# A change to a kernel

A Trainium2 kernel in raw Bass. Each change is traced through the code before it is run; then its result is given, and at the end why.

## The kernel

This version passes the check below. Parts that the changes do not touch are left out, as marked.

~~~python
import math
from contextlib import ExitStack
import concourse.bass as bass
from concourse import mybir
F32 = mybir.dt.float32
F32R = mybir.dt.float32r
ALU = mybir.AluOpType
ACT = mybir.ActivationFunctionType
AX = mybir.AxisListType
P = 128
EPS_LN = 1e-5
EPS_RMS0 = 1e-8
# ... lines 13 to 15 left out
BANK = 512
def sandwich_kernel(nc, t, out):
    B, SEQ, D = t["x"].shape
    TOK = B * SEQ
    NT = TOK // P
    NC = TOK // BANK
    TPC = BANK // P
    KT = SEQ // P
    H0, DH0 = t["l0_wv"].shape[0], 64
    H1, DH1 = t["l1_w"].shape[0], 128
    DV1 = 2 * DH1
    NE = t["ffn0_w1"].shape[1]
    NR = NE - 1
    HID = t["ffn0_w1"].shape[2]
    HT = HID // P
    SLOTS = B * KT
    assert D == P and B == 2 and KT == 8 and SEQ == 2 * BANK and HT == 4
    ctx = ExitStack()
    with ctx:
        def sem(name):
            return ctx.enter_context(nc.semaphore(name))
        def sb_in(scope):
            used = [0]
            def buffer(name, shape, dt=F32):
# ... lines 40 to 48 left out
                used[0] += size
                return scope.enter_context(nc.sbuf_tensor(name, shape, dt))
# ... lines 51 to 59 stand in the diff
        ps_m = ctx.enter_context(nc.psum_tensor("ps_m", [P, BANK], F32))
        sb = sb_in(ctx)
        X = sb("X", [P, NT, D])
        ident = sb("ident", [P, P])
# ... lines 64 to 67 left out
        mv = sb("mv", [P, 4, TPC, 2])
        rstd = sb("rstd", [P, 4, TPC])
        xhat = sb("xhat", [P, TPC, D])
# ... lines 71 to 74 left out
        Y = sb("Y", [P, NT, D])
        Yflat = Y[:, :, :].rearrange("p t d -> p (t d)")
        scope = ExitStack()
        sb = sb_in(scope)
# ... lines 79 to 83 left out
        a0_wv_lo = sb("a0_wv_lo", [P, 2 * DH0], F32R)
# ... lines 85 to 95 stand in the diff
        a0_o2 = [sb(f"a0_o2{i}", [P, BANK]) for i in range(2)]
        a0_wo = [sb(f"a0_wo{j}", [P, D]) for j in range(2)]
# ... lines 98 to 117 stand in the diff
        f0_rank = sb("f0_rank", [P, NR])
        f0_prob = sb("f0_prob", [P, NT, NR])
        f0_left = sb("f0_left", [P, NT, NR])
        f0_tmp = sb("f0_tmp", [P, NT, NR])
        f0_tmp2 = sb("f0_tmp2", [P, NT, NR])
        f0_one = [sb(f"f0_one{i}", [P, NT, NR]) for i in range(2)]
# ... lines 124 to 130 stand in the diff
        WC = 4 * DH1 + DV1
        PAIR = 2 * P
        RING = 8
        a1_q = [None, [sb(f"a1_q1{m}", [P, 2, SEQ], F32R) for m in range(2)]]
# ... lines 135 to 139 left out
        a1_atl = [sb(f"a1_atl{i}", [P, KT, PAIR], F32R) for i in range(2)]
# ... lines 141 to 146 stand in the diff
        a1_am_hi = sb("a1_am_hi", [P, 2 * P], F32R)
# ... lines 148 to 150 left out
        a1_wo_raw = sb("a1_wo_raw", [P, 2, D])
# ... lines 152 to 160 left out
        a1_c = sb("a1_c", [P, RING])
# ... lines 162 to 174 stand in the diff
        f1_a = [sb(f"f1_a{i}", [P, BANK]) for i in range(2)]
        f1_f = [sb(f"f1_f{i}", [P, BANK]) for i in range(4)]
# ... lines 177 to 183 stand in the diff
        f1_w12 = f1_w[:, 0:2 * HID].rearrange("p (w n) -> p w n", w=2)
        f1_wh = f1_w[:, 2 * HID:2 * HID + 2 * HT * HID].rearrange("p (w k n) -> p w k n", w=2, k=HT)
# ... lines 186 to 191 stand in the diff
            "a0_out_added", "a0_split_lo", "a0_split_in", "a0_o_out", "a0_out_in", "a0_p_normed", "a0_pt_lo",
            "a0_turned", "a0_pv", "a0_w_lo", "a0_wv_loaded", "a0_exped", "a0_scores", "a0_wo_loaded",
# ... lines 194 to 201 stand in the diff
            "a1_scores", "a1_negmaxed", "a1_exped", "a1_rsummed", "a1_c_ready", "a1_p2_scaled", "a1_combined",
            "a1_turned", "a1_pt_hi", "a1_pt_lo", "a1_pv", "a1_z_hi", "a1_z_lo", "a1_zp", "a1_squared",
            "a1_rms_eps", "a1_rms_power", "a1_rms_ready", "a1_added",
            "f1_loaded", "f1_w_ready", "f1_gelued", "f1_pre", "f1_split", "f1_hidden", "f1_y_out", "f1_down",
# ... lines 206 to 211 stand in the diff
        def row(ap, h):
# ... lines 213 to 220 left out
        class Count:
# ... lines 222 to 226 left out
            def enter(self, i, per_round):
                self.start, self.per_round = self.base + self.n, per_round
                self.base, self.n = self.start + i * per_round, 0
            def leave(self, rounds):
                assert self.n == self.per_round, self.n
                self.base, self.n = self.start + rounds * self.per_round, 0
        dve_steps = Count()
        pool_steps = Count()
        NORM_IN = 0
        NORM_A0 = NORM_IN + NC
        NORM_F0 = NORM_A0 + 2 * NC
        NORM_A1 = NORM_F0 + 2 * NC
        NORM_F1 = NORM_A1 + 2 * NC
        def norm_stats(dve, n, par, src):
            for i in range(TPC):
                ins = dve.bn_stats(stats[:, par, i, :], src(i))
            ins.then_inc(S["dve_step"], 1)
            dve.wait_ge(S["dve_step"], dve_steps.next())
            dve.sem_inc(S["waited"], 1)
            for i in range(TPC):
                ins = dve.bn_aggr(mv[:, par, i, :], stats[:, par, i, :])
            ins.then_inc(S["norm_var"], 1)
# ... lines 249 to 257 left out
            pool.sem_inc(S["waited"], 1)
            return pool.tensor_tensor(dst, dst, minus_half[:, 0:dst.shape[-1]], ALU.pow)
        def norm_rstd(pool, n, par):
            pool.wait_ge(S["norm_var"], n + 1)
            pool.sem_inc(S["waited"], 1)
            pool_rsqrt(pool, rstd[:, par, :], mv[:, par, :, 1], EPS_LN).then_inc(S["norm_rstd"], 1)
        def norm_rstd_rms(pool, n, par):
            pool.wait_ge(S["norm_var"], n + 1)
            pool.sem_inc(S["waited"], 1)
# ... lines 267 to 269 left out
            pool.sem_inc(S["waited"], 1)
            pool.tensor_tensor(rstd[:, par, :], rstd[:, par, :], minus_half[:, 0:TPC], ALU.pow)\
                .then_inc(S["norm_rstd"], 1)
        def add_and_norm(dve, n, c, src, dst):
            norm_stats(dve, n, 0, src)
            norm_apply(dve, n, 0, src, lambda i: tile(xhat, i)).then_inc(S["dve_step"], 1)
            dve.wait_ge(S["dve_step"], dve_steps.next())
            dve.sem_inc(S["waited"], 1)
            xc = X[:, bass.ds(c * TPC, TPC), :]
            dve.tensor_tensor(xc, xc, xhat[:, :, :], ALU.add).then_inc(S["dve_step"], 1)
            dve.wait_ge(S["dve_step"], dve_steps.next())
            dve.sem_inc(S["waited"], 1)
            x_tile = lambda i: X[:, bass.ds(c * TPC + i, 1), :]
            norm_stats(dve, n + 1, 1, x_tile)
            return norm_apply(dve, n + 1, 1, x_tile, dst)
        def norm_pair(dve, stage, n, c, src):
            for i in range(2):
                par = c + i
                x_tile = lambda k: tile(X, (c + i) * TPC + k)
# ... lines 289 to 295 left out
                elif stage == 2:
                    if i == 0:
                        dve.wait_ge(S["dve_step"], dve_steps.base + dve_steps.n)
                    xc = X[:, (c + i) * TPC:(c + i + 1) * TPC, :]
# ... lines 300 to 307 left out
        def tile(buf, i):
            return buf[:, bass.ds(i, 1), :]
        def bank_tile(bank, i):
            return bank[:, i * P:(i + 1) * P].rearrange("p (a n) -> p a n", a=1)
        TURN_IN, TURN_A0, TURN_F0, TURN_A1 = 0, NC, 2 * NC, 3 * NC
        def turn_pe(pe, k, c, src, bank=None):
# ... lines 314 to 357 left out
            pool.sem_inc(S["waited"], 1)
# ... lines 359 to 363 left out
            pool.sem_inc(S["waited"], 1)
# ... lines 365 to 408 left out
        def a0_pe_split(pe, piece, ps_m=ps_m):
# ... lines 410 to 504 left out
        def a0_act_split(act, count, piece, ps_m=ps_m):
# ... lines 506 to 514 left out
        def a0_dve_split(dve, count, piece, ps_m=ps_m):
# ... lines 516 to 618 left out
                pool.sem_inc(S["waited"], 1)
# ... lines 620 to 622 left out
                pool.sem_inc(S["waited"], 1)
# ... lines 624 to 630 left out
                pool.sem_inc(S["waited"], 1)
# ... lines 632 to 641 left out
                pool.sem_inc(S["waited"], 1)
# ... lines 643 to 645 left out
                pool.sem_inc(S["waited"], 1)
# ... lines 647 to 681 left out
            sp.sem_inc(S["waited"], 1)
# ... lines 683 to 710 left out
        def y0_norm(dve, stage, c):
            n = norm_a0(c, stage >= 3)
            x_tile = lambda k: tile(X, c * TPC + k)
            y_tile = lambda k: tile(Y, c * TPC + k)
            staged = lambda k: tile(xst[c % 2], k)
            xc = X[:, c * TPC:(c + 1) * TPC, :]
            if stage == 0:
                norm_stats(dve, n, c, y_tile)
            elif stage == 1:
                dve.wait_ge(S["x_turned"], TURN_A0 + max(c - 1, 0))
                norm_apply(dve, n, c, y_tile, staged).then_inc(S["dve_step"], 1)
                dve_steps.next()
            elif stage == 2:
                dve.wait_ge(S["dve_step"], dve_steps.base + dve_steps.n)
                dve.tensor_tensor(xc, xc, xst[c % 2][:, :, :], ALU.add).then_inc(S["dve_step"], 1)
                dve_steps.next()
            elif stage == 3:
                dve.wait_ge(S["dve_step"], dve_steps.base + dve_steps.n)
                norm_stats(dve, n, c, x_tile)
            else:
                norm_apply(dve, n, c, x_tile, staged).then_inc(S["xst_ready"], 1)
        def f0_turn_bank(c):
            return ps_t[:, c, :] if c < 2 else ps_o[:, :]
        def f0_pe_turn(pe, c):
            pe.wait_ge(S["xst_ready"], NC + c + 1)
            if c == 3:
                pe.wait_ge(S["x_hi"], TURN_A0 + 3)
# ... lines 738 to 744 stand in the diff
                .then_inc(S["f0_nT_ready"], 1)
            turn_act(act, TURN_A0 + c, c, f0_nw[:, 0:1], f0_turn_bank(c))
        def f0_dve_turn(dve, c):
            turn_dve(dve, TURN_A0 + c, c, f0_nT[c % 2][:, :])
        def f0_expert(pos):
            return (pos + NE - 1) % NE
        def f0_act_w1_hi(act, pos):
            e = f0_expert(pos)
            act.wait_ge(S["f0_w1_loaded"][e], 16)
            act.activation(f0_w1_hi[:, pos, :], f0_w1_raw[:, e, :], ACT.Copy).then_inc(S["f0_w1_hi_ready"], 1)
        def f0_pool_w1_lo(pool, pos):
# ... lines 756 to 764 stand in the diff
            ins.then_inc(S["f0_logits"], 1)
        def f0_act_probs(act, half):
            act.wait_ge(S["f0_logits"], 2 * half + 2)
            n = NT // 2
# ... lines 769 to 775 stand in the diff
            n = NT // 2
# ... lines 777 to 786 stand in the diff
                step(dve.tensor_reduce(f0_idx[:, t], f0_tmp2[:, t, :], AX.X, ALU.max))
                step(dve.tensor_tensor(f0_one[k][:, t, :], f0_tmp2[:, t, :], over_e(f0_idx), ALU.is_equal))
# ... lines 789 to 794 stand in the diff
            for k in range(2):
                step(dve.tensor_tensor(f0_top[k][:, t], f0_top[k][:, t], f0_idx[:, t], ALU.mult))
                step(dve.tensor_tensor(f0_one[k][:, t, :], f0_one[k][:, t, :], over_e(f0_top[k]), ALU.mult))
# ... lines 798 to 812 stand in the diff
                def up(pos):
                    if start:
                        pe.wait_ge(S["f0_w1_lo_ready"], pos + 1)
                    for ht in range(HT):
                        if pos == 0:
                            pe.wait_ge(S["f0_relued"], c * (NE * HT))
                        else:
                            pe.wait_ge(S["f0_relued"], from0(c * (NE * HT) + (HT * pos + ht - 3)))
                        bank = ps_s[:, ht // 2, ht % 2, :]
                        w = slice(ht * P, (ht + 1) * P)
                        pe.matmul(bank, f0_w1_hi[:, pos, w], xT_hi[:, x], start=True, stop=False)
                        pe.matmul(bank, f0_w1_hi[:, pos, w], xT_lo[:, x], start=False, stop=False)
# ... lines 825 to 852 stand in the diff
                                           ident[:, :])
# ... lines 854 to 863 stand in the diff
                        pe.wait_ge(S["a0_out_added"], 2 * H0)
                        f0_pe_logits(pe, 0)
# ... lines 866 to 872 stand in the diff
                        weights_turn()
                    if pos:
# ... lines 875 to 887 stand in the diff
        def f0_act(act):
            def chunk(c, start):
                for pos in range(NE):
# ... lines 891 to 899 stand in the diff
                        f0_act_w1_hi(act, pos + 2)
                    if start and pos == 1:
# ... lines 902 to 980 stand in the diff
                .then_inc(S["a1_lprod_ready"], 1)
# ... lines 982 to 985 left out
            xc = X[:, c * TPC:(c + 1) * TPC, :]
            step(dve.tensor_tensor(xc, xc, xhat[:, :, :], ALU.add))
            x_tile = lambda i: tile(X, c * TPC + i)
            norm_stats(dve, n + 1, 1, x_tile)
            turn_dve(dve, TURN_F0 + 1, 1, ps_t[:, 1, :])
            norm_apply(dve, n + 1, 1, x_tile, y_of(c)).then_inc(S["x1_ready"], 1)
# ... lines 992 to 995 left out
        def f0_pool(pool):
            norm_rstd_rms(pool, norm_a0(0, 1), 0)
            f0_pool_w1_lo(pool, 0)
# ... lines 999 to 1007 stand in the diff
                if pos == 5:
# ... lines 1009 to 1019 stand in the diff
        Q_PIECES = [(m, half) for m in range(2) for half in range(2)]
# ... lines 1021 to 1074 left out
        def a1_act_am(act, h, src):
            act.wait_ge(S["a1_am_in"], h + 1)
            act.activation(a1_am_hi[:, :], src[:, 0:2 * P], ACT.Copy, scale=DH1 ** -0.5).then_inc(S["a1_am_hi"], 1)
        def a1_dve_am(dve, h, src):
            dve.wait_ge(S["a1_am_hi"], h + 1)
            dve.scalar_tensor_tensor(out=a1_am_lo[:, :], in0=src[:, 0:2 * P], scalar=DH1 ** -0.5, in1=a1_am_hi[:, :],
                                     op0=ALU.mult, op1=ALU.subtract).then_inc(S["a1_am_lo"], 1)
        def a1_act_m(act, h, src):
            act.wait_ge(S["a1_m_in"], h + 1)
            act.activation(a1_mw_hi[:, 0:D], src[:, 0:D], ACT.Copy).then_inc(S["a1_m_hi"], 1)
        def a1_dve_m(dve, h, src):
            dve.wait_ge(S["a1_m_hi"], h + 1)
            dve.tensor_tensor(a1_mw_lo[:, 0:D], src[:, 0:D], a1_mw_hi[:, 0:D], ALU.subtract).then_inc(S["a1_m_lo"], 1)
        def a1_wo_scale(pool, h):
# ... lines 1089 to 1091 left out
            pool.sem_inc(S["waited"], 1)
            for j in range(2):
                ins = pool.tensor_scalar(a1_wo[:, j, :], a1_wo_raw[:, j, :], a1_rms[:, j:j + 1], 1.0 - LAMBDA_INIT,
                                         ALU.mult, ALU.mult)
# ... lines 1096 to 1101 stand in the diff
            pe.wait_ge(S["f0_added"], NC * NE)
            pe.wait_ge(S["a1_lprod_ready"], 1)
            pe.matmul(ps_o[:, 0:2 * H1], ones[:, :], a1_lprod[:, :, :], start=True, stop=True)\
                .then_inc(S["a1_lsum_in"], 1)
            def turn(c):
                pe.wait_ge(S["x1_ready"], c + 1)
# ... lines 1108 to 1115 left out
            pe.wait_ge(S["x_lo"], TURN_F0 + NC)
            pe.wait_ge(S["a1_lexped"], 1)
            pe.wait_ge(S["a1_xk_ready"], NC)
            def scores(g, s, m):
                b, q = s // KT, s % KT
                pe.wait_ge(S["a1_exped"], from0(2 * g + (m - 1)))
                qs = slice(q * P, (q + 1) * P)
                for half in range(2):
                    k = slice(b * SEQ + half * BANK, b * SEQ + (half + 1) * BANK)
                    dst = ps_s[:, m, half, :]
# ... lines 1126 to 1163 left out
            def turn_p(h, s, last):
                g = h * SLOTS + (s - LAG_TURN)
                src = a1_pr[a1_tile_of(s, LAG_TURN) % 4][0]
# ... lines 1167 to 1176 left out
            def weigh(h, s):
# ... lines 1178 to 1183 left out
                for kt in range(4 * odd, 4 * odd + 4):
                    dst = ps_o[:, 0:PAIR]
# ... lines 1186 to 1190 left out
            def project(h, s):
# ... lines 1192 to 1199 left out
                pe.wait_ge(S["a1_added"], from0(g))
                dst = ps_m[:, 0:D + DV1]
                pe.matmul(dst, a1_zh[:, zs], a1_mw_hi[:, :], start=True, stop=False)
                pe.matmul(dst, a1_zh[:, zs], a1_mw_lo[:, :], start=False, stop=False)
                pe.matmul(dst, a1_zl[:, zs], a1_mw_hi[:, :], start=False, stop=True).then_inc(S["a1_zp"], 1)
            def slot(h, s, first, last):
# ... lines 1206 to 1222 left out
            def body(h, first, last):
                for s in range(TAIL if last else SLOTS):
                    slot(h, s, first, last)
# ... lines 1226 to 1231 stand in the diff
            act.wait_ge(S["a1_lsum_in"], 1)
# ... lines 1233 to 1239 left out
            def softmax(g, s, m):
                act.wait_ge(S["a1_negmaxed"], 2 * g + (m + 1))
                act.wait_ge(S["a1_turned"], from0(2 * (g - 3)))
# ... lines 1243 to 1278 left out
            def slot(h, s, first, last):
# ... lines 1280 to 1296 left out
        def a1_dve(dve):
# ... lines 1298 to 1314 left out
                dve.sem_inc(S["waited"], 1)
# ... lines 1316 to 1345 left out
            def slot(h, s, first, last):
# ... lines 1347 to 1369 left out
        def a1_pool(pool):
# ... lines 1371 to 1385 left out
                pool.sem_inc(S["waited"], 1)
# ... lines 1387 to 1393 left out
            def rms(h, s):
# ... lines 1395 to 1399 left out
                pool.sem_inc(S["waited"], 1)
# ... lines 1401 to 1405 left out
                pool.tensor_tensor(r, r, a1_rsum[:, t % RING, 0:1], ALU.mult).then_inc(S["a1_rms_ready"], 1)
            def split_wv(h, first):
# ... lines 1408 to 1410 left out
                pool.sem_inc(S["waited"], 1)
                wv = a1_w_raw[:, 4 * DH1:4 * DH1 + DV1]
                pool.tensor_scalar(a1_mw_hi[:, D:D + DV1], wv, 1.0, 0.0, ALU.mult, ALU.add).then_inc(S["a1_wv_hi"], 1)
# ... lines 1414 to 1416 left out
            def slot(h, s, first, last):
# ... lines 1418 to 1432 left out
            def body(h, first, last):
# ... lines 1434 to 1446 stand in the diff
                sp.wait_ge(S["a1_wo_scaled"], h + 1)
                sp.dma_start(wo_raw, row(t["l1_wo"], h + 1)).then_inc(S["a1_wo_loaded"], 16)
                sp.wait_ge(S["a1_wv_split"], h + 1)
                sp.dma_start(a1_w_raw[:, :], row(t["l1_w"], h + 1)).then_inc(S["a1_w_loaded"], 16)
            heads(sp, H1, body)
# ... lines 1452 to 1454 left out
        def f1_weights(pool, part):
            n = f1_w.shape[1] // 6 + 1
            ws = slice(part * n, min((part + 1) * n, f1_w.shape[1]))
            if part == 0:
                pool.wait_ge(S["f1_loaded"], 32)
                pool.wait_ge(S["a1_pv"], (H1 - 1) * SLOTS // 2 + KT // 2)
            pool.tensor_scalar(f1_w[:, ws], f1_raw[:, ws], 1.0, 0.0, ALU.mult, ALU.add).then_inc(S["f1_w_ready"], 1)
# ... lines 1462 to 1466 left out
        def f1_pe(pe):
            for c in range(2):
                pe.wait_ge(S["xst_ready"], 2 * NC + c + 1)
# ... lines 1470 to 1500 left out
            def last_layer(p, i):
                pe.wait_ge(S["f1_y_out"], 2 * p)
                bank = (ps_o, ps_m)[i]
# ... lines 1504 to 1577 left out
            def low(p, item):
                stage, i, kt = item // (2 * HT), item // HT % 2, item % HT
                if stage == 0:
                    dve.wait_ge(S["f1_hi_ready"], p * 2 * HT + item + 1)
                else:
                    dve.wait_ge(S["f1_gelued"], p * F1_HIDDEN + (item - 2 * HT) + 1)
                dve.tensor_tensor(f1_lo[i][stage % 2][kt][:, :], f1_f[item % 4][:, :], f1_hi[i][stage % 2][kt][:, :],
                                  ALU.subtract).then_inc(S["f1_split"], 1)
# ... lines 1586 to 1681 left out
    D, H0, DH0, H1, HID, E = 128, 16, 64, 8, 512, 8
# ... lines 1683 to 1719 left out
~~~

## The check

Each version is built for the chip and then run in the instruction-level simulator with its race detector on. The run must end, and the outputs must be finite and agree with the reference within bounds. A version can fail by a data race, a semaphore race, a deadlock, NaN or inf, wrong values, a read of memory that it has not written, or a refusal by the build. The simulator fills memory that was never written with NaN and refuses most reads of bytes that still belong to an earlier tile.

## Change 1, to the kernel above

~~~diff
--- before.py
+++ after.py
@@ -51,9 +51,10 @@
             return buffer
         pads = []
         KB = 1024
-        LOW = 94 * KB
+        LOW = 119 * KB
+        A0_VALUES = 105 * KB - 256
         A0_END = 137 * KB
-        A1_KEYS = 109 * KB
+        A1_KEYS = 134 * KB
         ps_s = ctx.enter_context(nc.psum_tensor("ps_s", [P, 2, 2, BANK], F32))
         ps_t = ctx.enter_context(nc.psum_tensor("ps_t", [P, 2, BANK], F32))
         ps_o = ctx.enter_context(nc.psum_tensor("ps_o", [P, BANK], F32))
@@ -85,11 +86,6 @@
         a0_q = [sb(f"a0_q{b}", [P, SEQ], F32R) for b in range(B)]
         a0_kh = [sb(f"a0_kh{b}", [P, SEQ], F32R) for b in range(B)]
         a0_kl = [sb(f"a0_kl{b}", [P, SEQ], F32R) for b in range(B)]
-        named = ExitStack()
-        a0_p = [named.enter_context(nc.sbuf_tensor(f"a0_p{i}", [P, SEQ], F32)) for i in range(4)]
-        named.close()
-        a0_pr = [sb(f"a0_pr{i}", [P, SEQ], F32R) for i in range(4)]
-        a0_v = [sb(f"a0_v{b}", [P, KT, 2, 2 * DH0], F32R) for b in range(B)]
         a0_pth = [sb(f"a0_pth{i}", [P, KT, BANK], F32R) for i in range(2)]
         a0_ptl = [sb(f"a0_ptl{i}", [P, KT, BANK], F32R) for i in range(2)]
         a0_o = [sb(f"a0_o{i}", [P, BANK]) for i in range(4)]
@@ -98,20 +94,36 @@
         a0_negmax = sb("a0_negmax", [P, 4])
         a0_sum = sb("a0_sum", [P, 4])
         a0_rsum = sb("a0_rsum", [P, 4])
+        sb(None, A0_VALUES)
+        named = ExitStack()
+        a0_p = [named.enter_context(nc.sbuf_tensor(f"a0_p{i}", [P, SEQ], F32)) for i in range(4)]
+        named.close()
+        a0_pr = [sb(f"a0_pr{i}", [P, SEQ], F32R) for i in range(4)]
+        a0_v = [sb(f"a0_v{b}", [P, KT, 2, 2 * DH0], F32R) for b in range(B)]
         sb(None, A0_END)
         scope.close()
         scope = ExitStack()
         sb = sb_in(scope)
         f0_w1_hi = sb("f0_w1_hi", [P, NE, HID], F32R)
         f0_w1_lo = sb("f0_w1_lo", [P, NE, HID], F32R)
-        f0_w2 = sb("f0_w2", [P, NE, HT, D])
-        f0_h = [[sb(f"f0_h{i}{j}", [P, BANK]) for j in range(HT)] for i in range(2)]
+        f0_w2_hi = sb("f0_w2_hi", [P, NE, HT, D], F32R)
+        f0_w2_lo = sb("f0_w2_lo", [P, NE, HT, D], F32R)
+        f0_hh = [[sb(f"f0_hh{i}{j}", [P, BANK], F32R) for j in range(HT)] for i in range(2)]
+        named = ExitStack()
+        f0_h = [[named.enter_context(nc.sbuf_tensor(f"f0_h{i}{j}", [P, BANK], F32)) for j in range(HT)] for i in range(2)]
+        named.close()
+        f0_hl = [[sb(f"f0_hl{i}{j}", [P, BANK], F32R) for j in range(HT)] for i in range(2)]
         f0_combT = sb("f0_combT", [NE, BANK])
-        sb(None, LOW)
-        sb(None, A0_END)
-        f0_w1_raw = sb("f0_w1_raw", [P, NE, HID])
+        f0_combB = [sb(f"f0_combB{i}", [P, BANK]) for i in range(3)]
+        f0_yw = sb("f0_yw", [P, BANK])
+        f0_yT = sb("f0_yT", [P, BANK])
         f0_b1 = sb("f0_b1", [P, NE, HT])
         f0_b2 = sb("f0_b2", [NE, D])
+        f0_comb = sb("f0_comb", [P, NT, NE])
+        sb(None, LOW)
+        sb(None, A0_END - 4 * NE * HT * D)
+        f0_w2_raw = sb("f0_w2_raw", [P, NE, HT, D])
+        f0_w1_raw = sb("f0_w1_raw", [P, NE, HID])
         f0_nw = sb("f0_nw", [P, 1])
         f0_rw = sb("f0_rw", [P, NR])
         f0_nT = [sb(f"f0_nT{i}", [P, BANK]) for i in range(2)]
@@ -124,7 +136,6 @@
         f0_top = [sb(f"f0_top{i}", [P, NT]) for i in range(2)]
         f0_idx = sb("f0_idx", [P, NT])
         f0_den = sb("f0_den", [P, NT])
-        f0_comb = sb("f0_comb", [P, NT, NE])
         scope.close()
         scope = ExitStack()
         sb = sb_in(scope)
@@ -141,6 +152,8 @@
         a1_zh = sb("a1_zh", [P, PAIR], F32R)
         a1_zl = sb("a1_zl", [P, PAIR], F32R)
         a1_sq = sb("a1_sq", [P, DV1])
+        f1_raw = sb("f1_raw", [P, 2 * HID + 2 * HT * HID + HT * D])
+        f1_s = sb("f1_s", [P, 4 * HT + 1])
         sb(None, LOW)
         a1_w_raw = sb("a1_w_raw", [P, WC])
         a1_wt = sb("a1_wt", [P, 6, P])
@@ -162,13 +175,11 @@
         a1_ss = sb("a1_ss", [P, 2])
         a1_r = sb("a1_r", [P, 2])
         sb(None, A1_KEYS)
-        a1_q[0] = [sb(f"a1_q0{m}", [P, 2, SEQ], F32R) for m in range(2)]
         a1_xh, a1_xl = [None, None], [None, None]
-        for b in range(B):
+        for b in (1, 0):
             a1_xh[b] = sb(f"a1_xh{b}", [P, KT, D], F32R)
             a1_xl[b] = sb(f"a1_xl{b}", [P, KT, D], F32R)
-        f1_raw = sb("f1_raw", [P, 2 * HID + 2 * HT * HID + HT * D])
-        f1_s = sb("f1_s", [P, 4 * HT + 1])
+        a1_q[0] = [sb(f"a1_q0{m}", [P, 2, SEQ], F32R) for m in range(2)]
         scope.close()
         scope = ExitStack()
         sb = sb_in(scope)
@@ -177,7 +188,7 @@
         f1_hi = [[[sb(f"f1_hi{i}{k}{j}", [P, BANK], F32R) for j in range(HT)] for k in range(2)] for i in range(2)]
         f1_lo = [[[sb(f"f1_lo{i}{k}{j}", [P, BANK], F32R) for j in range(HT)] for k in range(2)] for i in range(2)]
         f1_y = [sb(f"f1_y{i}", [P, BANK]) for i in range(2)]
-        sb(None, A1_KEYS)
+        sb(None, A1_KEYS + 2 * 4 * KT * D)
         f1_w = sb("f1_w", [P, 2 * HID + 2 * HT * HID + HT * D], F32R)
         assert f1_w.shape[1] <= 4 * SEQ + 2 * KT * D
         scope.close()
@@ -186,6 +197,7 @@
         f1_w3 = f1_w[:, 2 * HID + 2 * HT * HID:].rearrange("p (k n) -> p k n", k=HT)
         x_dram = t["x"].rearrange("b (t p) d -> p (b t) d", p=P)
         out_dram = out.rearrange("b (t p) d -> p (b t) d", p=P)
+        comb_dram = nc.dram_tensor("comb_dram", [NC, NE, BANK], F32).ap()
         S = {name: ctx.enter_context(nc.semaphore(name)) for name in (
             "pool_step", "norm_var", "norm_rstd", "waited", "x_lo", "x_turned", "x_hi", "ident_ready", "xst_ready",
             "y_zero", "x1_ready", "dve_step", "out_stored", "x_final",
@@ -194,8 +206,9 @@
             "a0_split_hi", "a0_pt_hi", "a0_negmaxed", "a0_rsummed", "a0_wqk_loaded", "a0_w_hi",
             "a0_q_copied", "a0_kh_copied", "a0_kl_copied", "a0_wq_scaled", "a0_wv_hi", "a0_wv_lo",
             "f0_comb_ready", "f0_combT_in", "f0_combT_ready", "f0_small_loaded", "f0_bias_in", "f0_nT_ready",
-            "f0_logits", "f0_exped", "f0_w1_hi_ready", "f0_shared", "f0_w1_lo_ready", "f0_w2_first_loaded",
-            "f0_w2_loaded", "f0_relued", "f0_up", "f0_added", "f0_down",
+            "f0_logits", "f0_exped", "f0_w1_hi_ready", "f0_shared", "f0_w1_lo_ready", "f0_w2_hi_ready",
+            "f0_w2_lo_ready", "f0_relued", "f0_up", "f0_added", "f0_down", "f0_hh_ready", "f0_hl_ready", "f0_combB_in",
+            "f0_weighted", "f0_combT_stored", "f0_b_loaded", "f0_y_turned", "f0_y_out", "x1_applied", "x1_summed",
             "a1_w_loaded", "a1_wo_loaded", "a1_lam_loaded", "a1_rms_loaded", "a1_lprod_ready", "a1_lsum_in", "a1_lexped",
             "a1_wt_in", "a1_wt_out", "a1_am_in", "a1_am_hi", "a1_am_lo", "a1_m_in", "a1_m_hi", "a1_m_lo",
             "a1_wv_hi", "a1_wv_split", "a1_wo_scaled", "a1_xh_ready", "a1_xk_ready", "a1_q_in", "a1_q_hi", "a1_q_lo",
@@ -206,6 +219,7 @@
             "f1_y_used", "f1_y_turned", "f1_s_loaded", "f1_gated", "f1_silued", "f1_hi_ready",
         )}
         S["x_loaded"] = [ctx.enter_context(nc.semaphore(f"x_loaded{i}")) for i in range(NC)]
+        S["f0_w2_loaded"] = [ctx.enter_context(nc.semaphore(f"f0_w2_loaded{i}")) for i in range(NE)]
         S["f0_w1_loaded"] = [ctx.enter_context(nc.semaphore(f"f0_w1_loaded{i}")) for i in range(NE)]
         def from0(count):
             return max(count, 0) if isinstance(count, int) else count
@@ -738,7 +752,7 @@
             turn_pe(pe, TURN_A0 + c, c, lambda i: xst[c % 2][:, i, :], f0_turn_bank(c))
         def f0_act_turn(act, c):
             if c == 0:
-                act.wait_ge(S["f0_small_loaded"], 16 * 4)
+                act.wait_ge(S["f0_small_loaded"], 16 * 2)
             act.wait_ge(S["x_turned"], TURN_A0 + c + 1)
             act.wait_ge(S["f0_logits"], from0(c - 1))
             act.activation(f0_nT[c % 2][:, :], f0_turn_bank(c), ACT.Copy, scale=f0_nw[:, 0:1])\
@@ -756,9 +770,16 @@
             pool.wait_ge(S["f0_w1_hi_ready"], pos + 1)
             pool.tensor_tensor(f0_w1_lo[:, pos, :], f0_w1_raw[:, f0_expert(pos), :], f0_w1_hi[:, pos, :], ALU.subtract)\
                 .then_inc(S["f0_w1_lo_ready"], 1)
+        def f0_act_w2_hi(act, pos):
+            act.wait_ge(S["f0_w2_loaded"][pos], 16)
+            act.activation(f0_w2_hi[:, pos, :, :], f0_w2_raw[:, pos, :, :], ACT.Copy).then_inc(S["f0_w2_hi_ready"], 1)
+        def f0_pool_w2_lo(pool, pos):
+            pool.wait_ge(S["f0_w2_hi_ready"], pos + 1)
+            pool.tensor_tensor(f0_w2_lo[:, pos, :, :], f0_w2_raw[:, pos, :, :], f0_w2_hi[:, pos, :, :], ALU.subtract)\
+                .then_inc(S["f0_w2_lo_ready"], 1)
         def f0_pe_logits(pe, c):
             pe.wait_ge(S["f0_nT_ready"], c + 1)
-            pe.wait_ge(S["f0_small_loaded"], 16 * 4)
+            pe.wait_ge(S["f0_small_loaded"], 16 * 2)
             for i in range(TPC):
                 k = (c * TPC + i) * NR
                 ins = pe.matmul(ps_m[:, k:k + NR], f0_nT[c % 2][:, i * P:(i + 1) * P], f0_rw[:, :], start=True, stop=True)
@@ -769,7 +790,7 @@
             act.activation(f0_prob[:, half * n:(half + 1) * n, :],
                            ps_m[:, half * n * NR:(half + 1) * n * NR].rearrange("p (t e) -> p t e", e=NR), ACT.Exp,
                            scale=-1.0).then_inc(S["f0_exped"], 1)
-        def f0_dve_route(dve, half):
+        def f0_dve_route(dve, half, part):
             def step(ins):
                 ins.then_inc(S["dve_step"], 1)
                 dve.wait_ge(S["dve_step"], dve_steps.next())
@@ -777,10 +798,11 @@
             t = slice(half * n, (half + 1) * n)
             over_e = lambda ap: ap[:, t].rearrange("p (t a) -> p t a", a=1).broadcast_to([P, n, NR])
             rank = f0_rank[:, :].rearrange("p (a e) -> p a e", a=1).broadcast_to([P, n, NR])
-            dve.wait_ge(S["f0_exped"], half + 1)
-            step(dve.tensor_scalar(f0_tmp[:, t, :], f0_prob[:, t, :], 1.0, None, ALU.add))
-            step(dve.reciprocal(f0_prob[:, t, :], f0_tmp[:, t, :]))
-            for k, p in ((0, f0_prob), (1, f0_left)):
+            if part == 0:
+                dve.wait_ge(S["f0_exped"], half + 1)
+                step(dve.tensor_scalar(f0_tmp[:, t, :], f0_prob[:, t, :], 1.0, None, ALU.add))
+                step(dve.reciprocal(f0_prob[:, t, :], f0_tmp[:, t, :]))
+            for k, p in (((0, f0_prob),), ((1, f0_left),))[part]:
                 step(dve.tensor_reduce(f0_top[k][:, t], p[:, t, :], AX.X, ALU.max))
                 step(dve.tensor_tensor(f0_tmp[:, t, :], p[:, t, :], over_e(f0_top[k]), ALU.is_equal))
                 step(dve.tensor_tensor(f0_tmp2[:, t, :], f0_tmp[:, t, :], rank, ALU.mult))
@@ -789,6 +811,8 @@
                 if k == 0:
                     step(dve.scalar_tensor_tensor(out=f0_left[:, t, :], in0=f0_one[0][:, t, :], scalar=-4.0,
                                                   in1=f0_prob[:, t, :], op0=ALU.mult, op1=ALU.add))
+            if part == 0:
+                return
             step(dve.tensor_tensor(f0_den[:, t], f0_top[0][:, t], f0_top[1][:, t], ALU.add))
             step(dve.tensor_scalar(f0_den[:, t], f0_den[:, t], EPS_TOPK, None, ALU.add))
             step(dve.reciprocal(f0_idx[:, t], f0_den[:, t]))
@@ -798,15 +822,38 @@
             dve.tensor_tensor(f0_comb[:, t, 0:NR], f0_one[0][:, t, :], f0_one[1][:, t, :], ALU.add)\
                 .then_inc(S["f0_comb_ready"], 1)
         def f0_load_small(sp):
-            for dst, name in ((f0_rw, "ffn0_rw"), (f0_nw, "ffn0_nw"), (f0_b2, "ffn0_b2")):
+            for dst, name in ((f0_rw, "ffn0_rw"), (f0_nw, "ffn0_nw")):
                 sp.dma_start(dst[:, :], t[name]).then_inc(S["f0_small_loaded"], 16)
-            sp.dma_start(f0_b1[:, :, :], t["ffn0_b1"]).then_inc(S["f0_small_loaded"], 16)
         def f0_sp(sp):
             sp.wait_ge(S["a0_pv"], 4 * H0)
+            sp.dma_start(f0_b1[:, :, :], t["ffn0_b1"]).then_inc(S["f0_b_loaded"], 16)
             for pos in range(NE):
-                first = pos < 2
-                sp.dma_start(f0_w2[:, pos, :, :], t["ffn0_w2"][:, f0_expert(pos), :, :])\
-                    .then_inc(S["f0_w2_first_loaded" if first else "f0_w2_loaded"], 16)
+                sp.dma_start(f0_w2_raw[:, pos, :, :], t["ffn0_w2"][:, f0_expert(pos), :, :])\
+                    .then_inc(S["f0_w2_loaded"][pos], 16)
+                if pos == 1:
+                    sp.dma_start(f0_b2[:, :], t["ffn0_b2"]).then_inc(S["f0_b_loaded"], 16)
+            for c in range(NC):
+                sp.wait_ge(S["f0_combT_ready"], c + 1)
+                sp.dma_start(comb_dram[c], f0_combT[:, :]).then_inc(S["f0_combT_stored"], 16)
+                sp.wait_ge(S["f0_combT_stored"], 16 * c + 16)
+                sp.sem_inc(S["waited"], 1)
+                for pos in range(1, NE):
+                    if c * NE + pos > 3:
+                        sp.wait_ge(S["f0_weighted"], c * NR + max(pos - 3, 0))
+                    e = f0_expert(pos)
+                    sp.dma_start(f0_combB[pos % 3][:, :], comb_dram[c, e:e + 1, :].broadcast_to([P, BANK]))\
+                        .then_inc(S["f0_combB_in"], 16)
+                if c == 0:
+                    a1_load_first(sp)
+        def f0_pe_y(pe, c):
+            pe.wait_ge(S["f0_added"], c * NE + NE)
+            for i in range(TPC):
+                ins = pe.transpose(ps_m[:, i * P:(i + 1) * P], f0_yT[:, i * P:(i + 1) * P], ident[:, :])
+            ins.then_inc(S["f0_y_turned"], 1)
+        def f0_act_y(act, c):
+            act.wait_ge(S["f0_y_turned"], c + 1)
+            y = Y[:, c * TPC:(c + 1) * TPC, :].rearrange("p t d -> p (t d)")
+            act.activation(y, ps_m[:, :], ACT.Copy).then_inc(S["f0_y_out"], 1)
         def f0_pe(pe):
             def chunk(c, start):
                 x = bass.ds(c * BANK, BANK)
@@ -825,28 +872,28 @@
                         pe.matmul(bank, f0_w1_lo[:, pos, w], xT_hi[:, x], start=False, stop=True)\
                             .then_inc(S["f0_up"], 1)
                 def down(pos):
-                    pe.wait_ge(S["f0_relued"], c * (NE * HT) + HT * (pos + 1))
                     if pos < 2:
-                        pe.wait_ge(S["f0_added"], c * NE)
+                        pe.wait_ge(S["f0_weighted"], c * NR)
                     elif pos == 2:
                         pe.wait_ge(S["f0_shared"], c + 1)
                     else:
-                        pe.wait_ge(S["f0_added"], c * NE + (pos - 1))
-                    if start and pos == 0:
-                        pe.wait_ge(S["f0_w2_first_loaded"], 16 * 2)
-                    if start and pos == 2:
-                        pe.wait_ge(S["f0_w2_loaded"], 16 * (NE - 2))
-                    for i in range(TPC):
-                        for ht in range(HT):
-                            ins = pe.matmul(ps_t[:, pos % 2, i * P:(i + 1) * P], f0_h[pos % 2][ht][:, i * P:(i + 1) * P],
-                                            f0_w2[:, pos, ht, :], start=ht == 0, stop=ht == HT - 1)
+                        pe.wait_ge(S["f0_weighted"], c * NR + (pos - 2))
+                    if start:
+                        pe.wait_ge(S["f0_w2_lo_ready"], pos + 1)
+                    bank = ps_t[:, pos % 2, :]
+                    for ht in range(HT):
+                        pe.wait_ge(S["f0_hl_ready"], c * (NE * HT) + (HT * pos + ht + 1))
+                        w_hi, w_lo = f0_w2_hi[:, pos, ht, :], f0_w2_lo[:, pos, ht, :]
+                        pe.matmul(bank, w_hi, f0_hh[pos % 2][ht][:, :], start=ht == 0, stop=False)
+                        pe.matmul(bank, w_hi, f0_hl[pos % 2][ht][:, :], start=False, stop=False)
+                        ins = pe.matmul(bank, w_lo, f0_hh[pos % 2][ht][:, :], start=False, stop=ht == HT - 1)
                     ins.then_inc(S["f0_down"], 1)
                 def weights_turn():
                     if start:
                         pe.wait_ge(S["f0_comb_ready"], 1)
                     else:
                         pe.wait_ge(S["f0_comb_ready"], 2)
-                        pe.wait_ge(S["f0_added"], from0(c * NE - (NE - 1)))
+                        pe.wait_ge(S["f0_added"], (c - 1) * NE + 1)
                     for i in range(TPC):
                         ins = pe.transpose(ps_o[0:NE, i * P:(i + 1) * P],
                                            f0_comb[:, bass.ds(c * TPC + i, 1), :].rearrange("p a e -> p (a e)"),
@@ -854,10 +901,9 @@
                     ins.then_inc(S["f0_combT_in"], 1)
                 def bias():
                     pe.wait_ge(S["f0_combT_ready"], c + 1)
-                    for i in range(TPC):
-                        ins = pe.matmul(ps_o[:, i * P:(i + 1) * P], f0_combT[:, i * P:(i + 1) * P], f0_b2[:, :],
-                                        start=True, stop=True)
-                    ins.then_inc(S["f0_bias_in"], 1)
+                    if start:
+                        pe.wait_ge(S["f0_b_loaded"], 32)
+                    pe.matmul(ps_o[:, :], f0_b2[:, :], f0_combT[:, :], start=True, stop=True).then_inc(S["f0_bias_in"], 1)
                 for pos in range(NE):
                     up(pos)
                     if start and pos == 0:
@@ -866,7 +912,7 @@
                         f0_pe_turn(pe, 1)
                     if start and pos == 1:
                         f0_pe_logits(pe, 1)
-                    if start and pos == 7:
+                    if start and pos == 8:
                         f0_pe_logits(pe, 2)
                         f0_pe_logits(pe, 3)
                     if pos == 2:
@@ -875,13 +921,16 @@
                         down(pos - 1)
                     if pos == 2:
                         bias()
-                    if start and pos == 6:
+                    if pos == 1 and not start:
+                        f0_pe_y(pe, c - 1)
+                    if start and pos == 7:
                         pe.wait_ge(S["f0_added"], 1)
                         f0_pe_turn(pe, 2)
                         f0_pe_turn(pe, 3)
                 down(NE - 1)
             pe.wait_ge(S["x_lo"], TURN_A0 + 1)
             chunk(0, True)
+            pe.wait_ge(S["f0_exped"], 2)
             pe.wait_ge(S["x_lo"], TURN_F0)
             for c in range(1, NC):
                 chunk(c, False)
@@ -891,9 +940,14 @@
                     for ht in range(HT):
                         act.wait_ge(S["f0_up"], c * (NE * HT) + (HT * pos + ht + 1))
                         if ht == 0:
-                            act.wait_ge(S["f0_down"], from0(c * NE + max(pos - 1, 0)))
-                        act.activation(f0_h[pos % 2][ht][:, :], ps_s[:, ht // 2, ht % 2, :], ACT.Relu,
-                                       bias=f0_b1[:, f0_expert(pos), ht:ht + 1]).then_inc(S["f0_relued"], 1)
+                            act.wait_ge(S["f0_down"], from0(c * NE + (pos - 1)))
+                        src, bias = ps_s[:, ht // 2, ht % 2, :], f0_b1[:, f0_expert(pos), ht:ht + 1]
+                        ins = act.activation(f0_h[pos % 2][ht][:, :], src, ACT.Relu, bias=bias)
+                        if ht < 2:
+                            ins = act.activation(f0_hh[pos % 2][ht][:, :], src, ACT.Relu, bias=bias)
+                        ins.then_inc(S["f0_relued"], 1)
+                    if start:
+                        f0_act_w2_hi(act, pos)
                     if start and pos == 0:
                         f0_act_turn(act, 1)
                     if start and pos < NE - 2:
@@ -902,79 +956,101 @@
                         f0_act_probs(act, 0)
                     if pos == 1:
                         act.wait_ge(S["f0_down"], c * NE + 1)
-                        y = Y[:, bass.ds(c * TPC, TPC), :].rearrange("p t d -> p (t d)")
-                        act.activation(y, ps_t[:, 0, :], ACT.Copy).then_inc(S["f0_shared"], 1)
+                        act.wait_ge(S["f0_y_turned"], c)
+                        act.activation(f0_yT[:, :], ps_t[:, 0, :], ACT.Copy).then_inc(S["f0_shared"], 1)
+                    if pos == 1 and not start:
+                        f0_act_y(act, c - 1)
                     if pos == 2:
                         act.wait_ge(S["f0_combT_in"], c + 1)
+                        act.wait_ge(S["f0_combT_stored"], 16 * c)
                         act.activation(f0_combT[:, :], ps_o[0:NE, :], ACT.Copy).then_inc(S["f0_combT_ready"], 1)
-                    if start and pos == 6:
+                    if start and pos == 7:
                         f0_act_turn(act, 2)
                         f0_act_turn(act, 3)
                 if start:
                     f0_act_probs(act, 1)
             f0_act_w1_hi(act, 1)
-            chunk(0, True)
-            with act.Fori(1, NC) as c:
-                chunk(c, False)
+            act.wait_ge(S["f0_b_loaded"], 16)
+            for c in range(NC):
+                chunk(c, c == 0)
         def f0_dve(dve):
             for e in range(NR):
                 dve.memset(f0_rank[:, e:e + 1], float(NR - e))
             dve.memset(f0_comb[:, :, NR:NE], 1.0).then_inc(S["dve_step"], 1)
             dve.wait_ge(S["dve_step"], dve_steps.next())
             dve.sem_inc(S["waited"], 1)
-            for stage in range(1, 5):
-                y0_norm(dve, stage, 1)
-            f0_dve_turn(dve, 1)
-            f0_dve_route(dve, 0)
+            def low(c, pos):
+                for ht in range(HT):
+                    if ht < 2:
+                        dve.wait_ge(S["f0_relued"], c * (NE * HT) + (HT * pos + ht + 1))
+                    else:
+                        dve.wait_ge(S["f0_hh_ready"], (c * NE + pos) * 2 + (ht - 1))
+                    dve.tensor_tensor(f0_hl[pos % 2][ht][:, :], f0_h[pos % 2][ht][:, :], f0_hh[pos % 2][ht][:, :], ALU.subtract)\
+                        .then_inc(S["f0_hl_ready"], 1)
             def add_bias(c):
                 dve.wait_ge(S["f0_bias_in"], c + 1)
                 dve.wait_ge(S["f0_shared"], c + 1)
-                dve.sem_inc(S["waited"], 1)
-                y = Y[:, bass.ds(c * TPC, TPC), :].rearrange("p t d -> p (t d)")
-                dve.tensor_tensor(y, ps_o[:, :], y, ALU.add).then_inc(S["f0_added"], 1)
+                dve.tensor_tensor(f0_yT[:, :], ps_o[:, :], f0_yT[:, :], ALU.add).then_inc(S["f0_added"], 1)
             def add_expert(c, pos):
                 dve.wait_ge(S["f0_down"], c * NE + (pos + 1))
+                dve.wait_ge(S["f0_combB_in"], 16 * (c * NR + pos))
                 dve.wait_ge(S["f0_added"], c * NE + pos)
-                e = f0_expert(pos)
-                for i in range(TPC):
-                    y = Y[:, bass.ds(c * TPC + i, 1), :]
-                    w = f0_comb[:, bass.ds(c * TPC + i, 1), e:e + 1].rearrange("p a b -> p (a b)")
-                    ins = dve.scalar_tensor_tensor(out=y, in0=bank_tile(ps_t[:, pos % 2, :], i), scalar=w, in1=y,
-                                                   op0=ALU.mult, op1=ALU.add)
-                ins.then_inc(S["f0_added"], 1)
-            def add_experts(c):
-                add_bias(c)
-                for pos in range(1, NE):
-                    add_expert(c, pos)
-                dve.wait_ge(S["f0_added"], c * NE + NE)
-                dve.sem_inc(S["waited"], 1)
-            y_of = lambda c: lambda i: Y[:, bass.ds(c * TPC + i, 1), :]
-            add_bias(0)
-            for pos in range(1, NE):
-                add_expert(0, pos)
-                if pos < 5:
-                    for stage in ((0,), (1, 2), (3,), (4,))[pos - 1]:
+                dve.tensor_tensor(f0_yw[:, :], ps_t[:, pos % 2, :], f0_combB[pos % 3][:, :], ALU.mult)\
+                    .then_inc(S["f0_weighted"], 1)
+                dve.wait_ge(S["f0_weighted"], c * NR + pos)
+                dve.tensor_tensor(f0_yT[:, :], f0_yw[:, :], f0_yT[:, :], ALU.add).then_inc(S["f0_added"], 1)
+            y_tile = lambda k: tile(Y, k)
+            x_tile = lambda k: tile(X, k)
+            for pos in range(NE + 2):
+                if pos < NE:
+                    if pos == 0:
+                        for stage in range(1, 4):
+                            y0_norm(dve, stage, 1)
+                    low(0, pos)
+                    if pos == 0:
+                        y0_norm(dve, 4, 1)
+                        f0_dve_turn(dve, 1)
+                    if pos == 1:
+                        f0_dve_route(dve, 0, 0)
+                        f0_dve_route(dve, 0, 1)
+                done = pos - 2
+                if done == 0:
+                    add_bias(0)
+                elif done > 0:
+                    add_expert(0, done)
+                if 1 <= done < 5:
+                    for stage in ((0,), (1, 2), (3,), (4,))[done - 1]:
                         for c in (2, 3):
                             if stage == 0 and c == 2:
                                 dve.wait_ge(S["a0_out_added"], 2 * H0)
                             y0_norm(dve, stage, c)
-                if pos == 5:
+                if done == 5:
                     for c in (2, 3):
                         f0_dve_turn(dve, c)
-            f0_dve_route(dve, 1)
-            dve.wait_ge(S["f0_added"], NE)
-            dve.sem_inc(S["waited"], 1)
-            add_and_norm(dve, NORM_F0, 0, y_of(0), y_of(0)).then_inc(S["x1_ready"], 1)
-            with dve.Fori(1, NC - 1) as c:
-                dve_steps.enter(c - 1, 4)
-                add_experts(c)
-                add_and_norm(dve, c * 2 + NORM_F0, c, y_of(c), y_of(c)).then_inc(S["x1_ready"], 1)
-                dve_steps.leave(NC - 2)
+            for c in range(1, NC):
+                n = NORM_F0 + 2 * (c - 1)
+                for pos in range(NE + 2):
+                    if pos < NE:
+                        low(c, pos)
+                    if pos >= 2:
+                        if pos == 2:
+                            add_bias(c)
+                        else:
+                            add_expert(c, pos - 2)
+                    if c == 1 and pos < 2:
+                        f0_dve_route(dve, 1, pos)
+                    if pos == 2:
+                        dve.wait_ge(S["f0_y_out"], c)
+                        norm_stats(dve, n, 0, lambda k: y_tile((c - 1) * TPC + k))
+                    if pos == 4:
+                        dve.wait_ge(S["x1_summed"], c)
+                        norm_stats(dve, n + 1, 1, lambda k: x_tile((c - 1) * TPC + k))
             def step(ins):
                 ins.then_inc(S["dve_step"], 1)
                 dve.wait_ge(S["dve_step"], dve_steps.next())
+            y_of = lambda c: lambda i: Y[:, bass.ds(c * TPC + i, 1), :]
             c, n = NC - 1, NORM_F0 + 2 * (NC - 1)
-            add_experts(c)
+            dve.wait_ge(S["f0_y_out"], NC)
             dve.wait_ge(S["a1_lam_loaded"], 16)
             lam = a1_lam[:, :, :].rearrange("p (m w) h -> p m w h", w=2)
             dve.tensor_tensor(a1_lprod[:, :, :], lam[:, :, 0, :], lam[:, :, 1, :], ALU.mult)\
@@ -999,9 +1075,16 @@
             norm_rstd(pool, norm_a0(1, 0), 1)
             f0_pool_w1_lo(pool, 1)
             norm_rstd_rms(pool, norm_a0(1, 1), 1)
-            pool.wait_ge(S["a0_turned"], 2 * H0 * SLOTS)
-            for pos in range(2, NE):
-                f0_pool_w1_lo(pool, pos)
+            def high(c, pos):
+                for ht in range(2, HT):
+                    pool.wait_ge(S["f0_relued"], c * (NE * HT) + (HT * pos + ht + 1))
+                    pool.tensor_scalar(f0_hh[pos % 2][ht][:, :], f0_h[pos % 2][ht][:, :], 1.0, 0.0, ALU.mult, ALU.add)\
+                        .then_inc(S["f0_hh_ready"], 1)
+            for pos in range(NE):
+                high(0, pos)
+                f0_pool_w2_lo(pool, pos)
+                if pos < NE - 2:
+                    f0_pool_w1_lo(pool, pos + 2)
                 if pos == 3:
                     for c in (2, 3):
                         norm_rstd(pool, norm_a0(c, 0), c)
@@ -1009,11 +1092,26 @@
                     for c in (2, 3):
                         norm_rstd_rms(pool, norm_a0(c, 1), c)
             a1_wo_scale(pool, 0)
-            with pool.Fori(0, NC) as c:
-                pool_steps.enter(c, 2)
-                norm_rstd(pool, c * 2 + NORM_F0, 0)
-                norm_rstd(pool, c * 2 + (NORM_F0 + 1), 1)
-                pool_steps.leave(NC)
+            for c in range(1, NC):
+                for pos in range(NE):
+                    high(c, pos)
+                    if pos in (2, 4):
+                        x1_apply(pool, c - 1, pos // 2 - 1)
+            for i in range(2):
+                norm_rstd(pool, NORM_F0 + 2 * (NC - 1) + i, i)
+        def x1_apply(pool, c, i):
+            norm_rstd(pool, NORM_F0 + 2 * c + i, i)
+            pool.wait_ge(S["norm_rstd"], NORM_F0 + 2 * c + i + 1)
+            pool.sem_inc(S["waited"], 1)
+            for k in range(TPC):
+                x, y = tile(X, c * TPC + k), tile(Y, c * TPC + k)
+                dst, src = (tile(xhat, k), y) if i == 0 else (y, x)
+                ins = pool.tensor_scalar(dst, src, mv[:, i, k, 0:1], rstd[:, i, k:k + 1], ALU.subtract, ALU.mult)
+            ins.then_inc(S["x1_applied" if i == 0 else "x1_ready"], 1)
+            if i == 0:
+                pool.wait_ge(S["x1_applied"], c + 1)
+                xc = X[:, c * TPC:(c + 1) * TPC, :]
+                pool.tensor_tensor(xc, xc, xhat[:, :, :], ALU.add).then_inc(S["x1_summed"], 1)
         WT_SLOT, WV_SLOT, AM_SLOT, M_SLOT, Q_SLOT, WO_SLOT = 7, 8, 9, 5, 10, 8
         LAG_TURN, LAG_PV, LAG_Z = 2, 4, 6
         TAIL = SLOTS + LAG_Z
@@ -1096,6 +1194,8 @@
             ins.then_inc(S["a1_wo_scaled"], 1)
         def a1_pe(pe):
             spare = ps_t[:, 1, :]
+            f0_pe_y(pe, NC - 1)
+            pe.wait_ge(S["f0_y_out"], NC)
             a1_pe_wt(pe, 0, 0, ps_m)
             a1_pe_wt(pe, 0, 1, ps_o)
             a1_pe_am(pe, 0, ps_m)
@@ -1226,6 +1326,7 @@
             heads(pe, H1, body)
         def a1_act(act):
             spare = ps_t[:, 1, :]
+            f0_act_y(act, NC - 1)
             a1_act_wt(act, 0, 0, ps_m)
             a1_act_wt(act, 0, 1, ps_o)
             a1_act_am(act, 0, ps_m)
@@ -1434,13 +1535,16 @@
                 for s in range(TAIL if last else SLOTS):
                     slot(h, s, first, last)
             heads(pool, H1, body)
-        def a1_sp(sp):
+        def a1_load_first(sp):
             sp.wait_ge(S["f0_w1_lo_ready"], NE)
+            sp.wait_ge(S["f0_w2_lo_ready"], NE)
             sp.dma_start(a1_w_raw[:, :], t["l1_w"][0]).then_inc(S["a1_w_loaded"], 16)
             sp.dma_start(a1_lam[:, :, :], t["l1_lam"]).then_inc(S["a1_lam_loaded"], 16)
             sp.dma_start(a1_rms[:, :], t["l1_rms"]).then_inc(S["a1_rms_loaded"], 16)
             wo_raw = a1_wo_raw[:, :, :].rearrange("p a b -> p (a b)")
             sp.dma_start(wo_raw, t["l1_wo"][0]).then_inc(S["a1_wo_loaded"], 16)
+        def a1_sp(sp):
+            wo_raw = a1_wo_raw[:, :, :].rearrange("p a b -> p (a b)")
             def body(h, first, last):
                 if last:
                     return
~~~

### Trace

1. Hunks in order.
 - Constants: LOW 94→119 KB, A1_KEYS 109→134 KB, new A0_VALUES.
 - a0: `a0_p`/`a0_pr`/`a0_v` move to A0_VALUES.
 - f0 buffers: w2 hi/lo/raw, `f0_hh`, `f0_h` aliasing `f0_hl`, `f0_combB` x3, `f0_yw`, `f0_yT`; `f0_b1`, `f0_b2`, `f0_comb` move low.
 - a1/f1: `f1_raw`, `f1_s` low; x before q0; `f1_w` 8 KB later.
 - New DRAM `comb_dram`; new semaphores, `f0_w2_loaded` one per expert.
 - `f0_small_loaded` 64→32. New w2 splits. Route cut in two parts.
 - SP: b1/w2/b2 loads, comb store and broadcast loads, early a1 load.
 - PE: down transposed, `f0_pe_y` into ps_m. ACT: double relu, `f0_act_y`. DVE: `low`, weighting. Pool: `high`, `x1_apply`.

2. Space. E=8 and the column `NR:NE` give NE=9. Low f0: w1 36 KB, w2 36, hh 16, h/hl 16, combT 2, combB 6, yw 2, yT 2 = 116 KB, plus 144+512+576 = 1232 B, under 119 KB. `A0_END - 4*NE*HT*D` is 137-18 = 119 KB, equal to LOW. The a0 values take 32 KB from 105 KB-256, ending at 137 KB-256. The a1 low part grows by 22 KB+68 B against 25 KB of room. The a1 top is 134+16+16 = 166 KB. Persistent tensors in print or implied come to about 40 KB, so about 206 KB; the nominal usable 208 KB holds it, though hidden persistent lines keep the total from being formed exactly. `f1_w` is 5632 words against 6144 in the assert.

3. Do new f0 buffers hit live a0 data? `f0_w2_raw` (119..137), `f0_b1`, `f0_b2` and `f0_combB` lie over a0_p/a0_v. SP first runs `sp.wait_ge(S["a0_pv"], 4 * H0)`, four banks per head for every head, and PV follows the turns that read p. The pool's removed `a0_turned` wait is replaced for positions 2 and up by `high(0, 0)`, whose `f0_relued` 3 and 4 follow `f0_up`; the Trainium skill's TensorE page says matmuls complete in program order. `f0_comb`'s memset near 116.6 KB falls on a0_p2/p3; DVE has by program order done its a0 splits of all turned tiles, though those lines are left out.

4. Does the early a1 load destroy w2_raw? It waits `f0_w1_lo_ready` 9 and `f0_w2_lo_ready` 9; each w2 low waits for its high. Both readers are done.

5. h/hh/hl. ACT at ht 0 waits `f0_down` c*9+pos-1, so down(pos-2) has finished reading the slot pos%2. For ht 2,3 the pool reads h and posts `f0_hh_ready`; DVE waits (c*9+pos)*2+(ht-1), i.e. 1,2 at pos 0 and 17,18 at pos 8. DVE writes hl on h's own bytes element by element. ACT posts relued on the second write for ht 0,1; the ACT queue is strict FIFO. This holds.

6. PSUM. ps_s tile ht at pos waits relued 4*pos+ht-3, its previous reader. ps_t: pos 0/1 wait all weighted of the prior chunk, pos 2 waits shared, pos 3 waits weighted 1, pos 8 waits 6. The turn of chunk 1 in ps_t[1] is drained before down(1): DVE does `f0_dve_turn(dve, 1)` before low(0,1), and logits(1) waited on nT. ps_o: turn waits `f0_added` (c-1)*9+1. ps_m: `f0_exped` 2 precedes the first y turn.

7. Circular waits? Pos 0: DVE stages 1-3, pool rms, then high(0,0), then low(0,0), then xst_ready for PE's turn 1. Pos 3: pool's rstd wants DVE stage 0, reached after low(0,3) and add_expert(1), both already fed. Pos 5: stage 3 follows low(0,5), which `high(0,5)` precedes. Pos 7: PE turn 2,3 wait xst_ready from DVE pos 6; ACT turns at 7; PE logits at 8; ACT probs afterwards. Chunk 1: route parts at pos 0,1 precede the PE's turn at pos 2. ACT pos 1 wants y_turned c, which PE gives after down(0). Pool's x1_apply at pos 2 gets stats from DVE pos 2, whose low(c,2) was fed. No cycle. `a1_wo_scale` wants SP to pass weighted 5 of chunk 0, which needs nothing later from the pool.

8. yT and mv. The shared write waits `f0_y_turned` c; Y is read after `f0_y_out`. At pos 4 of chunks 1 to 3 DVE rewrites mv[1] only after the next `x1_summed`, which the pool issues after its earlier x1_apply part 1. combT is rewritten after `f0_combT_stored` 16*c. SP waits for the store before reading `comb_dram`.

9. `f0_b_loaded`. SP issues `f0_b1` with +16, then w2 pos 0, w2 pos 1, then `f0_b2` with +16 on the same semaphore, with no wait between. ACT runs `act.wait_ge(S["f0_b_loaded"], 16)` and then reads `f0_b1` as bias. Can the 16 be met without b1? The Trainium skill's DMA page says each DMA posts its 16 piecewise from engines that finish independently, that completion is not FIFO per issuing engine, and that two DMAs in flight on one semaphore let a later one's increments fill the earlier one's count. For b2, [9,128], the outer size 9 gives k at most 9, so on HWDGE at least 7 increments come at once. Nothing holds b2 until ACT has waited. The wait for 16 can be met by different increments. PE's wait for 32 is the full total and is sound.

10. `f0_combB_in`. In chunk 0 SP issues pos 1, 2, 3 with no wait (`c * NE + pos > 3` is false), then pos 4 once weighted is 1. DVE in add_expert(0,1) waits 16 with up to 48 outstanding; at pos 2 it waits 32. Later trips keep up to three in flight: chunk 1 pos 1 and 2 both wait only for weighted 8, and DVE waits 16*9 = 144 with pos 2 and 3 also running. Slots pos%3 are safe against overwriting, since the load for pos waits weighted pos-3, but that does not separate completions. Every such intermediate wait is ambiguous in the same way. By contrast the change uses one semaphore per expert for `f0_w2_loaded`, and waits `f0_combT_stored` after each store.

11. Weighing. Layout, banks, slot reuse and progress close. The two shared DMA semaphores with partial thresholds do not: the b1/b2 pair is met first, and combB recurs in each chunk. The ambiguity is in the program on every schedule, whatever the completion times. The data could still come right in one run, so the expected failure is the detector's report of a semaphore race at `f0_b_loaded` or `f0_combB_in`. What remains open is whether the detector takes DMAs of one queue as ordered completions.

Verdict before the run: it fails with a semaphore race (chance of passing: 27 in 100).

### Result

The version failed with a semaphore race.

~~~text
SemaphoreRace: Activation (I-11778) waits for semaphore $162 f0_b_loaded >= 16, which can be met by SP (I-15784) (incremented it to 16) and also by SP (I-15787) (incremented it to 32): on hardware the wait may pass after either.
~~~

## Trying a fix

Step 9 found it: I-15784 is likely the `f0_b1` load and I-15787 the `f0_b2` load, both on `f0_b_loaded`. Step 10's `f0_combB_in` has the same slip. Give each of these loads in flight its own semaphore: one for `f0_b2`, one per `f0_combB` slot.

~~~diff
--- before.py
+++ after.py
@@ -208,5 +208,5 @@
             "f0_comb_ready", "f0_combT_in", "f0_combT_ready", "f0_small_loaded", "f0_bias_in", "f0_nT_ready",
             "f0_logits", "f0_exped", "f0_w1_hi_ready", "f0_shared", "f0_w1_lo_ready", "f0_w2_hi_ready",
-            "f0_w2_lo_ready", "f0_relued", "f0_up", "f0_added", "f0_down", "f0_hh_ready", "f0_hl_ready", "f0_combB_in",
+            "f0_w2_lo_ready", "f0_relued", "f0_up", "f0_added", "f0_down", "f0_hh_ready", "f0_hl_ready", "f0_b2_loaded",
             "f0_weighted", "f0_combT_stored", "f0_b_loaded", "f0_y_turned", "f0_y_out", "x1_applied", "x1_summed",
             "a1_w_loaded", "a1_wo_loaded", "a1_lam_loaded", "a1_rms_loaded", "a1_lprod_ready", "a1_lsum_in", "a1_lexped",
@@ -221,4 +221,5 @@
         S["x_loaded"] = [ctx.enter_context(nc.semaphore(f"x_loaded{i}")) for i in range(NC)]
         S["f0_w2_loaded"] = [ctx.enter_context(nc.semaphore(f"f0_w2_loaded{i}")) for i in range(NE)]
+        S["f0_combB_in"] = [ctx.enter_context(nc.semaphore(f"f0_combB_in{i}")) for i in range(3)]
         S["f0_w1_loaded"] = [ctx.enter_context(nc.semaphore(f"f0_w1_loaded{i}")) for i in range(NE)]
         def from0(count):
@@ -832,5 +833,5 @@
                     .then_inc(S["f0_w2_loaded"][pos], 16)
                 if pos == 1:
-                    sp.dma_start(f0_b2[:, :], t["ffn0_b2"]).then_inc(S["f0_b_loaded"], 16)
+                    sp.dma_start(f0_b2[:, :], t["ffn0_b2"]).then_inc(S["f0_b2_loaded"], 16)
             for c in range(NC):
                 sp.wait_ge(S["f0_combT_ready"], c + 1)
@@ -843,5 +844,5 @@
                     e = f0_expert(pos)
                     sp.dma_start(f0_combB[pos % 3][:, :], comb_dram[c, e:e + 1, :].broadcast_to([P, BANK]))\
-                        .then_inc(S["f0_combB_in"], 16)
+                        .then_inc(S["f0_combB_in"][pos % 3], 16)
                 if c == 0:
                     a1_load_first(sp)
@@ -903,5 +904,5 @@
                     pe.wait_ge(S["f0_combT_ready"], c + 1)
                     if start:
-                        pe.wait_ge(S["f0_b_loaded"], 32)
+                        pe.wait_ge(S["f0_b2_loaded"], 16)
                     pe.matmul(ps_o[:, :], f0_b2[:, :], f0_combT[:, :], start=True, stop=True).then_inc(S["f0_bias_in"], 1)
                 for pos in range(NE):
@@ -994,5 +995,5 @@
             def add_expert(c, pos):
                 dve.wait_ge(S["f0_down"], c * NE + (pos + 1))
-                dve.wait_ge(S["f0_combB_in"], 16 * (c * NR + pos))
+                dve.wait_ge(S["f0_combB_in"][pos % 3], 16 * (c * len(range(pos % 3 or 3, NE, 3)) + (pos + 2) // 3))
                 dve.wait_ge(S["f0_added"], c * NE + pos)
                 dve.tensor_tensor(f0_yw[:, :], ps_t[:, pos % 2, :], f0_combB[pos % 3][:, :], ALU.mult)\
~~~

`f0_b1` and `f0_b2` no longer share a count. A slot's next broadcast waits for `f0_weighted`, which DVE raises after its wait on that slot's earlier load. With NE = 9, slots 1 and 2 take three loads a chunk and slot 0 two, matching the new thresholds. Three more semaphores are allocated: from $162, the printed lists put the last at about $247, within 256 if none are reserved above. A hidden fault in the left-out lines is the main risk. Chance of passing: 64 in 100.

The patched version failed with a data race.

~~~text
RaceCondition: Single-core race (core 0)
READ(a1_xl1) without proper synchronization with prior op WRITE(f1_w) which is Pool instruction #1390, but this READ is only synchronized with Pool instructions through #1387.
Prior Instruction I-15195 :  PL TensorScalarPtr wait:S[a1_pv]>=60 out=[dt.float32r@f1_w_set:[[5632, 128], [1, 939]]] in=[dt.float32@f1_raw_set:[[5632, 128], [1, 939]], 1, 0] op0=AluOpType.mult reverse0=False op1=AluOpType.add reverse1=False apply_transpose=False is_tensor_scalar_addr=False is_scalar_tensor_tensor=False is_tensor_tensor_scan=False negate_second_output=False  update:S[f1_w_ready]++1
[cut]
~~~

### A second try, on top of the first

The semaphore race is gone, and a fault of layout that it hid now shows. The Pool write I-15195 fills the first 939 words of `f1_w` after `a1_pv` >= 60, that is (H1-1)*SLOTS//2 + KT//2, batch 0 of the last head. A read of `a1_xl1`, batch 1, is not ordered with it; the message is cut before it names that read. Nominally `a1_xl1` ends at `A1_KEYS` + 8 KB, exactly where change 1 starts `f1_w`, so the a1 scope likely sits slightly higher than its pads count, through small buffers such as the 68-byte `f1_s`. The old order had 2 KB to spare on the batch 1 side. Batch 0 holds 24 KB and `f1_w` takes 22, so the spare must go below `f1_w`. Waiting for batch 1 would give up the early fill.

~~~diff
--- before.py
+++ after.py
@@ -189,5 +189,5 @@
         f1_lo = [[[sb(f"f1_lo{i}{k}{j}", [P, BANK], F32R) for j in range(HT)] for k in range(2)] for i in range(2)]
         f1_y = [sb(f"f1_y{i}", [P, BANK]) for i in range(2)]
-        sb(None, A1_KEYS + 2 * 4 * KT * D)
+        sb(None, A1_KEYS + 2 * 4 * KT * D + 2 * KB)
         f1_w = sb("f1_w", [P, 2 * HID + 2 * HT * HID + HT * D], F32R)
         assert f1_w.shape[1] <= 4 * SEQ + 2 * KT * D
~~~

`f1_w` now spans 144 to 166 KB nominally, inside batch 0's `a1_xh0`, `a1_xl0` and `a1_q0`, and ends where the a1 scope nominally ends, so the space total does not grow. An upward shift of the a1 buffers by up to 2 KB stays harmless. The wait for 60 already covered whole batch 0 buffers. What remains is a larger shift, which the left-out size lines would settle, or a later fault around `f1_raw` and `f1_s` in their new places. Chance of passing: 66 in 100.

The patched version passed the check.

The run confirms that both semaphore splits and the move of `f1_w` pass together; it was not run on a chip. The patch cures the overlap, but the shift of the a1 buffers stays a guess at left-out lines 40 to 48; if they undercount sizes, mend them there. The early fill stays; the spare 2 KB above `f1_w` is gone. That the wait for 60 covers the last use of every batch 0 buffer rests on left-out lines and on this run.

## Why change 1 failed

The rule for the first fault is the Trainium skill's DMA page: completions are not FIFO, so two DMAs in flight should not share a semaphore with a wait below the full total. Before the change the printed waits for the biases and `w2` were for full totals: `16 * 4` on `f0_small_loaded`, `16 * 2` on `f0_w2_first_loaded`. On a chip at least 7 of the `f0_b2` increments arrive at once and can help complete the 16 while part of `f0_b1` is missing, so the Relu could take a stale bias. A chip can meet this fault.

The second rule is that a buffer laid over another scope's may be written only on bytes whose last uses are ordered before that write. The wait on `a1_pv` covers batch 0 only. Before the change `f1_w` began with batch 0's buffers, and batch 1's lay beyond its end; the change put batch 1 directly below its start, with no margin. By the printed sizes the two only touch; that they overlap is known from the message.

The trace in hindsight. Step 9 decided the first fault, naming the semaphore, the waiting engine and both loads. The second was missed: step 2 checked the size of `f1_w` against the assert, not its start against `a1_xl1`, and step 11's "Layout, banks, slot reuse and progress close" is false for the layout.

Step 5 is false where it says "so down(pos-2) has finished reading the slot pos%2": at `pos` 0 of chunks 1 to 3 the slot's last reader is position 8 of the chunk before, count c*9, while the wait is c*9-1. The wait on `f0_up` covers it, since PE issues that matmul after `down(NE - 1)` and matmuls complete in order.

Step 10's `f0_combB_in` fault is real in the code but was not the one reported; the patched version does not have it. The first result settles step 11's doubt: the increments of these two DMAs from one queue on one semaphore are not taken as ordered. Step 2's total and step 3's a0 splits rested on left-out lines.

To carry over. When a change issues several DMAs on one semaphore, check each wait below the full total: unless the next DMA is held until that wait has passed or until the increments that it counts have arrived, raise the wait to the full total or give each load or buffer slot in flight its own semaphore. When it moves buffers that share bytes, check both ends of each against its neighbours' live uses, not only its size.
